# A change to a kernel

A Trainium2 kernel in raw Bass. Each change is traced through the code before it is run; then its result is given, and at the end why.

## The inputs

From the reference program:

~~~python
kernel_name = 'mk_dlrm_tower_d1_rec_r8_a0dd41'
~~~

The reference program's inputs, by name, type and shape:

~~~text
r_dense_t: float32 [2048, 256]
ids: int32 [2048, 26]
tbl_0: float32 [1000, 64]
tbl_1: float32 [1000, 64]
tbl_2: float32 [1250, 64]
tbl_3: float32 [1000, 64]
tbl_4: float32 [1250, 64]
tbl_5: float32 [125000, 64]
tbl_6: float32 [1250, 64]
tbl_7: float32 [1000, 64]
tbl_8: float32 [12500, 64]
tbl_9: float32 [1250, 64]
tbl_10: float32 [1000, 64]
tbl_11: float32 [1250, 64]
tbl_12: float32 [125000, 64]
tbl_13: float32 [1000, 64]
tbl_14: float32 [1000, 64]
tbl_15: float32 [1250, 64]
tbl_16: float32 [12500, 64]
tbl_17: float32 [125000, 64]
tbl_18: float32 [1000, 64]
tbl_19: float32 [12500, 64]
tbl_20: float32 [1250, 64]
tbl_21: float32 [1000, 64]
tbl_22: float32 [1000, 64]
tbl_23: float32 [1250, 64]
tbl_24: float32 [1000, 64]
tbl_25: float32 [1250, 64]
W_top1: float32 [768, 512]
b_top1: float32 [512]
W_top2: float32 [512, 256]
b_top2: float32 [256]
W_top3: float32 [256, 1]
L0_rec_Wd: float32 [128, 256]
L0_rec_gd: float32 [128]
L0_rec_bd: float32 [128]
L0_rec_Ws: float32 [128, 64]
L0_rec_gs: float32 [128]
L0_rec_bs: float32 [128]
L0_rec_Wsi: float32 [32, 26]
L0_rec_gsi: float32 [32]
L0_rec_bsi: float32 [32]
L0_rec_Wl: float32 [512, 528]
L0_rec_gl: float32 [512]
L0_rec_bl: float32 [512]
~~~

## The kernel

This version passes the check below. Parts that the changes do not touch are left out, as marked.

~~~python
from contextlib import ExitStack
import concourse.bass as bass
from concourse import mybir
F32 = mybir.dt.float32
I32 = mybir.dt.int32
F32R = mybir.dt.float32r
ALU = mybir.AluOpType
ACT = mybir.ActivationFunctionType
AX_X = mybir.AxisListType.X
P = 128
BATCH = 2048
N_TABLES = 26
D_SPARSE = 64
D_DENSE = 256
E = 128
PROJ = 32
MAXD = 512
DIMS_IN_USE = 384
TOP1 = 512
TOP2 = 256
EPS = 1e-5
TILES = BATCH // P
QUAD = 4
GROUPS = P // QUAD
CHUNKS = 8
GPC = GROUPS // CHUNKS
SLOTS = GPC * QUAD
ROWS = QUAD * N_TABLES
MIX_K = ROWS + 1
BLOCKS = P * N_TABLES // P // 2
ZCOLS = PROJ + 2
EXTRA = 66
CONST_ROW = 64
ZK = DIMS_IN_USE // P
DK = D_DENSE // P
BATCHES = [(0, 4), (4, 7), (7, 10), (10, 13)]
FIRST_PAIR, LAST_PAIR = 0, TILES // 2 - 1
PAIR_Q = 8
PAIR_CHUNKS = 5
PAIR_PARTS = [(0, 16, 0, 0, 0), (16, 16, 0, 1, 0), (8, 16, 8, 2, 0), (24, 8, 8, 3, 0), (24, 8, 24, 3, 64),
              (16, 16, 16, 4, 0)]
ZQ = PAIR_CHUNKS + 1
PAIR_PARTS.append((0, PROJ, PROJ, PAIR_CHUNKS, 0))
ZS_PARTS = [(0, 3), (3, ZQ)]
ZS_DMAS = [QUAD * sum(lo <= cc < hi for _, _, _, cc, _ in PAIR_PARTS) for lo, hi in ZS_PARTS]
WL_STEPS = {6: (0, 1), 7: (2,), 0: (3, 4, 5)}
def at_least(count):
    return max(count, 0) if isinstance(count, int) else count
def columns():
# ... lines 50 to 55 left out
def dlrm_tower(nc, rows, ids, row_offsets, dense, ws, mix, bs_row, gs_rows, wd, wl_pairs, wl_x, pick_p, pick_q, ident,
               cols, w1, w2, y):
    where, n_cols = columns()
    with ExitStack() as ctx:
        def sb(name, shape, dt=F32):
            return ctx.enter_context(nc.sbuf_tensor(name, shape, dt))
        def bank(name):
            return ctx.enter_context(nc.psum_tensor(name, [P, 512], F32))
        def sem(name):
            return ctx.enter_context(nc.semaphore(name))
        col = sb("col_sb", [P, n_cols])
        ident_sb = sb("ident_sb", [P, P])
# ... lines 68 to 78 left out
        wd_sb = sb("wd_sb", [P, DK, E])
# ... lines 80 to 92 left out
        w1_sb = sb("w1_sb", [P, ZK + DK, TOP1])
        w2_sb = sb("w2_sb", [P, TOP1 // P, TOP2])
        ones = sb("ones_sb", [P, 1])
        zero_one = sb("zero_one", [P, 2])
# ... lines 97 to 101 left out
        gate_dve = sb("gate_dve", [1, 1])
# ... lines 103 to 115 left out
        zs = [sb(f"zs{b}", [P, ZQ, P]) for b in range(2)]
        dense_x = [sb(f"dense_x{b}", [P, DK, P]) for b in range(2)]
        x_stats = sb("x_stats", [P, 6])
        x_mv = sb("x_mv", [P, 2])
        x_sd = sb("x_sd", [P, 1])
        x_r = sb("x_r", [P, 1])
        xn = sb("xn_sb", [P, E])
        x_t = [sb(f"x_t{b}", [P, P]) for b in range(2)]
        o_stats = sb("o_stats", [P, 6])
        o_mv = sb("o_mv", [P, 2])
        o_sd = sb("o_sd", [P, 1])
        o_r = sb("o_r", [P, 1])
        zn = sb("zn_sb", [P, DIMS_IN_USE])
        zs_hi = sb("zs_hi", [P, ZQ, P], F32R)
        zs_lo = sb("zs_lo", [P, ZQ, P], F32R)
        top_in = sb("top_in", [P, ZK + DK, P])
        h1 = sb("h1_sb", [P, TOP1 // P, P])
        h2 = sb("h2_sb", [P, TOP2 // P, P])
        y_rows = sb("y_rows", [1, TILES, P])
        p_emb = bank("p_emb")
        p_y0 = [bank(f"p_y0_{b}") for b in range(2)]
        p_y1 = [bank(f"p_y1_{b}") for b in range(2)]
        p_z = bank("p_z")
        p_out = bank("p_out")
        p_mlp = bank("p_mlp")
        def c(name, i=0, p0=0, p1=P):
            return col[p0:p1, where[name][0] + i:where[name][0] + i + 1]
        weights_in = sem("weights_in")
        late_weights_in = sem("late_weights_in")
        top_weights_in = sem("top_weights_in")
# ... lines 146 to 166 left out
        z_ready = sem("z_ready")
        zt_ready = sem("zt_ready")
        zs_in = [[sem(f"zs_in{b}_{part}") for part in range(2)] for b in range(2)]
        dense_x_in = [sem(f"dense_x_in{b}") for b in range(2)]
        dense_m_in = sem("dense_m_in")
        x_mm = sem("x_mm")
        x_sd_ready = sem("x_sd_ready")
        x_step = sem("x_step")
        xn_ready = sem("xn_ready")
        xt_tp = sem("xt_tp")
        x_ready = sem("x_ready")
        sx_mm = sem("sx_mm")
        sx_ready = sem("sx_ready")
        out_mm = sem("out_mm")
        o_step = sem("o_step")
        o_sd_ready = sem("o_sd_ready")
        zn_ready = sem("zn_ready")
        z_tp = sem("z_tp")
        z_t_ready = sem("z_t_ready")
        top1_mm = sem("top1_mm")
        zs_hi_ready = sem("zs_hi_ready")
        zs_lo_ready = sem("zs_lo_ready")
        h1_ready = sem("h1_ready")
        top2_mm = sem("top2_mm")
        h2_ready = sem("h2_ready")
        top3_mm = sem("top3_mm")
        y_ready = sem("y_ready")
# ... lines 194 to 198 left out
        mix_sum_ready = sem("mix_sum_ready")
# ... lines 200 to 203 left out
        wl_extra_ready = sem("wl_extra_ready")
        wl_hi_ready = sem("wl_hi_ready")
        wl_lo_ready = sem("wl_lo_ready")
        SMALL_LOADS, LATE_LOADS, TOP_LOADS = 9, 4, 2
        block = ctx.enter_context(nc.Block())
        def tile_no(it, b):
            return it * 2 + b
        def exists(t):
            return 0 <= t < TILES if isinstance(t, int) else True
        def is_chunk(s):
            return 0 <= s < TILES * CHUNKS if isinstance(s, int) else True
        def walk(engine, pair):
            pair(FIRST_PAIR)
            with engine.Fori(FIRST_PAIR + 1, LAST_PAIR) as it:
                pair(it)
            pair(LAST_PAIR)
            pair(LAST_PAIR + 1)
        @block.sync
        def _(sp):
            for b in range(2):
                sp.dma_start(ids_raw[:, b, :], ids[b]).then_inc(ids_in[b], 16)
            sp.dma_start(offs[:], row_offsets).then_inc(weights_in, 16)
            sp.dma_start(ws_sb[:], ws).then_inc(weights_in, 16)
            sp.dma_start(ident_sb[:], ident).then_inc(weights_in, 16)
            sp.dma_start(mix_sb[0:ROWS], mix).then_inc(weights_in, 16)
            sp.dma_start(wd_sb[:], wd).then_inc(weights_in, 16)
            sp.dma_start(dense_x[0][:], dense[0]).then_inc(dense_x_in[0], 16)
            sp.dma_start(col[:], cols).then_inc(weights_in, 16)
            sp.dma_start(gs_sb[:], gs_rows).then_inc(weights_in, 16)
            for b in range(2):
                sp.dma_start(y0s[b][ROWS:MIX_K], bs_row).then_inc(weights_in, 16)
            sp.dma_start(pick_p_sb[:], pick_p).then_inc(late_weights_in, 16)
            sp.dma_start(pick_q_sb[:], pick_q).then_inc(late_weights_in, 16)
            sp.dma_start(wlx_raw[:], wl_x).then_inc(late_weights_in, 16)
            sp.dma_start(wl_raw[:], wl_pairs).then_inc(late_weights_in, 16)
            sp.dma_start(w1_sb[:], w1).then_inc(top_weights_in, 16)
            sp.dma_start(w2_sb[:], w2).then_inc(top_weights_in, 16)
            sp.wait_ge(mix_sum_ready, 1)
            sp.dma_start(mix_sb[ROWS:MIX_K], mix_sum[:].rearrange("o (j p) -> o j p", j=QUAD)).then_inc(mix_sum_in, 16)
            def tile(it, b):
                t = tile_no(it, b)
                if exists(t - 2):
                    sp.wait_ge(top1_mm, at_least((t - 2) * 2))
                    sp.dma_start(top_in[:, ZK:ZK + DK, :], dense[t - 2]).then_inc(dense_m_in, 16)
                if exists(t + 1):
                    sp.wait_ge(x_mm, at_least(t))
                    sp.dma_start(dense_x[1 - b][:], dense[t + 1]).then_inc(dense_x_in[1 - b], 16)
                if exists(t + 2):
                    sp.wait_ge(idx_ready, at_least(t + 1))
                    sp.dma_start(ids_raw[:, b, :], ids[t + 2]).then_inc(ids_in[b], 16)
                if exists(t - 1):
                    sp.wait_ge(zt_ready, at_least(t * CHUNKS))
                    for p0, n_p, q0, cc, row in PAIR_PARTS:
                        n_q = PAIR_Q if cc < PAIR_CHUNKS else 2
                        part = 0 if cc < ZS_PARTS[0][1] else 1
                        for j in range(QUAD):
                            sp.dma_start(zs[1 - b][row:row + n_p * n_q, cc, 32 * j:32 * j + 32],
                                         zt[1 - b][32 * j + p0:32 * j + p0 + n_p, q0:q0 + n_q, :]
                                         ).then_inc(zs_in[1 - b][part], 16)
            def pair(it):
                for b in range(2):
                    tile(it, b)
            walk(sp, pair)
            sp.wait_ge(y_ready, TILES)
            sp.dma_start(y, y_rows[:]).then_inc(y_out, 16)
            sp.wait_ge(y_out, 16)
        @block.gpsimd
        def _(pool):
            def tile(it, b):
                t = tile_no(it, b)
                if not exists(t):
                    return
                pool.wait_ge(constants_set, 1)
                pool.wait_ge(idx_ready, at_least(t + 1))
                pool.wait_ge(gate_passed, at_least(t))
                nc.gpsimd.tensor_tensor(gate[:, 1:2], gate[:, 0:1], gate[:, 0:1], ALU.add).then_inc(gate_passed, 1)
                for i in range(BLOCKS):
                    for h in range(2):
                        blk = h * BLOCKS + i
                        nc.gpsimd.indirect_dma_start(
                            emb[b][:, i, h, :], None, rows,
                            bass.IndirectOffsetOnAxis(ap=idx[:, b, blk:blk + 1], axis=0),
                        ).then_inc(rows_in[b][i], 16)
            def pair(it):
                for b in range(2):
                    tile(it, b)
            walk(pool, pair)
        @block.tensor
        def _(pe):
# ... lines 293 to 299 left out
                last.then_inc(emb_tp, 1)
            def x_matmul(t, b):
                pe.wait_ge(dense_x_in[b], at_least((t - b) * 8 + 16))
                pe.wait_ge(y_ready, at_least(t - 2))
                for kc in range(DK):
                    last = nc.tensor.matmul(p_mlp[:, 0:E], dense_x[b][:, kc, :], wd_sb[:, kc, :],
                                            start=kc == 0, stop=kc == DK - 1)
                last.then_inc(x_mm, 1)
            def fold_matmul():
                pe.wait_ge(late_weights_in, 16 * LATE_LOADS)
                pe.wait_ge(fold_ready, 1)
                for cc in range(PAIR_CHUNKS):
                    nc.tensor.matmul(p_out[0:EXTRA, :], fold_z[:, cc, :], wl_raw[:, cc, :], start=cc == 0, stop=False)
                nc.tensor.matmul(p_out[0:EXTRA, :], fold_x[:], wlx_raw[:], start=False, stop=True).then_inc(fold_mm, 1)
            def wl_matmul(t, k):
                if k == 6:
                    pe.wait_ge(zs_lo_ready, at_least(2 * t + 1))
                    pe.wait_ge(zn_ready, at_least(t))
                    pe.wait_ge(wl_lo_ready, 1)
                if k == 0:
                    pe.wait_ge(zs_lo_ready, at_least(2 * t + 2))
                for cc in WL_STEPS[k]:
                    n = P if cc < PAIR_CHUNKS else EXTRA
                    for z, w in ((zs_hi, wl_hi), (zs_hi, wl_lo), (zs_lo, wl_hi)):
                        last = nc.tensor.matmul(p_out[:], z[0:n, cc, :], w[0:n, cc, :],
                                                start=cc == 0 and z is zs_hi and w is wl_hi,
                                                stop=cc == ZQ - 1 and z is zs_lo)
                if k == 0:
                    last.then_inc(out_mm, 1)
            def x_transpose(t):
                pe.wait_ge(xn_ready, at_least(t + 1))
                nc.tensor.transpose(p_mlp[:, 0:P], xn[:], ident_sb[:]).then_inc(xt_tp, 1)
            pe.wait_ge(centred, 2)
            nc.tensor.matmul(p_mlp[0:1, 0:P], ones[0:ROWS, :], mix_sb[0:ROWS].rearrange("r j p -> r (j p)"),
                             start=True, stop=True).then_inc(mix_sum_mm, 1)
            pe.wait_ge(weights_in, 16 * SMALL_LOADS)
            pe.wait_ge(mix_sum_ready, 1)
            x_matmul(0, 0)
            embed_transposes(0, 0, 0)
            pe.wait_ge(mix_sum_in, 16)
            pe.wait_ge(ws_lo_ready, 1)
            def step(it, b, k):
# ... lines 342 to 374 left out
                                                    nbuf[m][:, slot, 0:PROJ], nbuf[m][:, slot, :],
                                                    start=True, stop=True, tile_position=(0, 32 * j))
                    last.then_inc(z_ready, 1)
                if k == 0 and exists(t):
                    x_transpose(t)
                if k == 1 and exists(t):
                    pe.wait_ge(x_ready, at_least(t + 1))
                    nc.tensor.matmul(p_mlp[CONST_ROW:CONST_ROW + 2, 0:P], zero_one[:], x_t[b][:],
                                     start=True, stop=True, tile_position=(0, CONST_ROW)).then_inc(sx_mm, 1)
                if k in (6, 7) and exists(t - 1):
                    wl_matmul(t - 1, k)
                if k == 0 and exists(t - 2):
                    wl_matmul(t - 2, k)
                if k == 2 and exists(t - 2):
                    pe.wait_ge(zn_ready, at_least(t - 1))
                    if exists(t):
                        pe.wait_ge(sx_ready, at_least(t + 1))
                    else:
                        pe.wait_ge(y_ready, at_least(t - 2))
                    for kc in range(ZK):
                        last = nc.tensor.transpose(p_mlp[:, kc * P:(kc + 1) * P], zn[:, kc * P:(kc + 1) * P],
                                                   ident_sb[:])
                    last.then_inc(z_tp, 1)
                if k in (3, 4) and exists(t - 2):
                    if k == 3:
                        pe.wait_ge(z_t_ready, at_least(t - 1))
                        pe.wait_ge(dense_m_in, at_least((t - 1) * 16))
                        pe.wait_ge(top_weights_in, 16 * TOP_LOADS)
                    for mo in range(2 * (k - 3), 2 * (k - 3) + 2):
                        for kc in range(ZK + DK):
                            last = nc.tensor.matmul(p_mlp[:, mo * P:(mo + 1) * P], w1_sb[:, kc, mo * P:(mo + 1) * P],
                                                    top_in[:, kc, :], start=kc == 0, stop=kc == ZK + DK - 1)
                    last.then_inc(top1_mm, 1)
                if k == 5 and exists(t - 2):
                    pe.wait_ge(h1_ready, at_least(t - 1))
                    for mo in range(TOP2 // P):
                        for kc in range(TOP1 // P):
                            last = nc.tensor.matmul(p_mlp[:, mo * P:(mo + 1) * P], w2_sb[:, kc, mo * P:(mo + 1) * P],
                                                    h1[:, kc, :], start=kc == 0, stop=kc == TOP1 // P - 1)
                    last.then_inc(top2_mm, 1)
                if k == 6 and exists(t - 2):
                    pe.wait_ge(h2_ready, at_least(t - 1))
                    for kc in range(TOP2 // P):
                        last = nc.tensor.matmul(p_mlp[0:1, 0:P], c("w3", kc), h2[:, kc, :],
                                                start=kc == 0, stop=kc == TOP2 // P - 1)
                    last.then_inc(top3_mm, 1)
                if k == 7 and exists(t + 1):
                    x_matmul(t + 1, 1 - b)
                if k == 4 and isinstance(t, int) and t == 0:
                    fold_matmul()
            def pair(it):
                for b in range(2):
                    for k in range(CHUNKS):
                        step(it, b, k)
            walk(pe, pair)
        @block.scalar
        def _(act):
            def embed_copy(t, q):
                lo, hi = BATCHES[q]
                act.wait_ge(emb_tp, at_least(t * 4 + q + 1))
                act.wait_ge(y0_ready, at_least((t - 1) * CHUNKS + 2 * q + 3))
                nc.scalar.copy(emb_hi[:, lo * P:hi * P], p_emb[:, 0:(hi - lo) * P]).then_inc(emb_hi_ready, 1)
            def x_root(t):
                act.wait_ge(x_step, at_least(t * 3 + 2))
                nc.scalar.activation(x_sd[:], x_mv[:, 1:2], ACT.Sqrt, bias=eps[:]).then_inc(x_sd_ready, 1)
            def x_copy(t, b):
                act.wait_ge(xt_tp, at_least(t + 1))
                act.wait_ge(n_ready, at_least((t - 1) * CHUNKS))
                act.wait_ge(sx_mm, at_least(t - 1))
                nc.scalar.activation(x_t[b][:], p_mlp[:, 0:P], ACT.Identity, scale=c("gd"),
                                     bias=c("bd")).then_inc(x_ready, 1)
            act.wait_ge(constants_set, 1)
            act.wait_ge(weights_in, 16 * SMALL_LOADS)
            act.wait_ge(centred, 1)
            nc.scalar.copy(ws_hi[:], ws_sb[:]).then_inc(ws_hi_ready, 1)
            x_root(0)
            embed_copy(0, 0)
            def prepare_weights(k):
                if k == 5:
                    act.wait_ge(fold_mm, 1)
                    nc.scalar.copy(wl_extra[:], p_out[0:EXTRA, :]).then_inc(wl_extra_ready, 1)
                    act.wait_ge(wl_scaled, 1)
                    act.wait_ge(wl_extra_ready, 1)
                    for cc in range(PAIR_CHUNKS):
                        nc.scalar.copy(wl_hi[:, cc, :], wl_raw[:, cc, :])
                    nc.scalar.copy(wl_hi[0:EXTRA, PAIR_CHUNKS, :], wl_extra[:]).then_inc(wl_hi_ready, 1)
            def step(it, b, k):
                t = tile_no(it, b)
# ... lines 463 to 481 left out
                if is_chunk(s - 1):
                    m = (k - 1) % 2
                    act.wait_ge(y1_ready, at_least(s))
                    nc.scalar.activation(y1sq[:].rearrange("e s p -> e (s p)"), p_y1[m][:], ACT.Square
                                         ).then_inc(sq_ready, 1)
                if is_chunk(s - 3):
                    kz, bz = (k - 3) % CHUNKS, b if k >= 3 else 1 - b
                    act.wait_ge(z_ready, at_least(s - 2))
                    if kz == 0:
                        for part in range(2):
                            act.wait_ge(zs_in[b][part], at_least(it * (16 * ZS_DMAS[part])))
                    nc.scalar.copy(zt[bz][:, :, GPC * kz:GPC * (kz + 1)].rearrange("p q g -> p g q"),
                                   p_z[:, 0:GPC * ZCOLS].rearrange("p (g q) -> p g q", g=GPC)).then_inc(zt_ready, 1)
                if k == 0 and exists(t):
                    x_copy(t, b)
                if k == 1 and exists(t):
                    act.wait_ge(sx_mm, at_least(t + 1))
                    act.wait_ge(zs_lo_ready, at_least(2 * (t - 1)))
                    nc.scalar.activation(zs[b][CONST_ROW:CONST_ROW + 2, ZQ - 1, :],
                                         p_mlp[CONST_ROW:CONST_ROW + 2, 0:P], ACT.Identity,
                                         bias=c("one", 0, CONST_ROW, CONST_ROW + 2)).then_inc(sx_ready, 1)
                if k == 1 and exists(t - 2):
                    act.wait_ge(o_step, at_least((t - 2) * 3 + 2))
                    nc.scalar.activation(o_sd[:], o_mv[:, 1:2], ACT.Sqrt, bias=eps[:]).then_inc(o_sd_ready, 1)
                if k == 2 and exists(t - 2):
                    act.wait_ge(z_tp, at_least(t - 1))
                    for kc in range(ZK):
                        last = nc.scalar.activation(top_in[:, kc, :], p_mlp[:, kc * P:(kc + 1) * P], ACT.Identity,
                                                    scale=c("gl", kc), bias=c("bl", kc))
                    last.then_inc(z_t_ready, 1)
                if k == 4 and exists(t - 2):
                    act.wait_ge(top1_mm, at_least((t - 1) * 2))
                    for mo in range(TOP1 // P):
                        last = nc.scalar.activation(h1[:, mo, :], p_mlp[:, mo * P:(mo + 1) * P], ACT.Relu,
                                                    bias=c("b1", mo))
                    last.then_inc(h1_ready, 1)
                if k in (5, 7) and exists(t - 1):
                    part = 0 if k == 5 else 1
                    lo, hi = ZS_PARTS[part]
                    act.wait_ge(zs_in[1 - b][part], at_least((it + b) * (16 * ZS_DMAS[part])))
                    if part == 0:
                        act.wait_ge(out_mm, at_least(t - 1))
                    else:
                        act.wait_ge(sx_ready, at_least(t))
                    nc.scalar.copy(zs_hi[:, lo:hi, :], zs[1 - b][:, lo:hi, :]).then_inc(zs_hi_ready, 1)
                if k == 5 and exists(t - 2):
                    act.wait_ge(top2_mm, at_least(t - 1))
                    for mo in range(TOP2 // P):
                        last = nc.scalar.activation(h2[:, mo, :], p_mlp[:, mo * P:(mo + 1) * P], ACT.Relu,
                                                    bias=c("b2", mo))
                    last.then_inc(h2_ready, 1)
                if k == 6 and exists(t - 2):
                    act.wait_ge(top3_mm, at_least(t - 1))
                    nc.scalar.copy(y_rows[:, t - 2, :], p_mlp[0:1, 0:P]).then_inc(y_ready, 1)
                if k == 7 and exists(t + 1):
                    x_root(t + 1)
                if isinstance(t, int) and t == 0:
                    prepare_weights(k)
            def pair(it):
                for b in range(2):
                    for k in range(CHUNKS):
                        step(it, b, k)
            walk(act, pair)
        @block.vector
        def _(dve):
            def x_norm(t):
                dve.wait_ge(x_mm, at_least(t + 1))
                nc.vector.bn_stats(x_stats[:], p_mlp[:, 0:E]).then_inc(x_step, 1)
                dve.wait_ge(x_step, at_least(t * 3 + 1))
                nc.vector.memset(gate_dve[:], 0.0)
                nc.vector.bn_aggr(x_mv[:], x_stats[:]).then_inc(x_step, 1)
                dve.wait_ge(x_sd_ready, at_least(t + 1))
                nc.vector.reciprocal(x_r[:], x_sd[:]).then_inc(x_step, 1)
                dve.wait_ge(x_step, at_least(t * 3 + 3))
                dve.wait_ge(xt_tp, at_least(t))
                nc.vector.tensor_scalar(xn[:], p_mlp[:, 0:E], x_mv[:, 0:1], x_r[:], ALU.subtract, ALU.mult
                                        ).then_inc(xn_ready, 1)
            def embed_rest(t, q):
                lo, hi = BATCHES[q]
                dve.wait_ge(emb_hi_ready, at_least(t * 4 + q + 1))
                nc.vector.tensor_tensor(emb_lo[:, lo * P:hi * P], p_emb[:, 0:(hi - lo) * P],
                                        emb_hi[:, lo * P:hi * P].bitcast(F32), ALU.subtract).then_inc(emb_lo_ready, 1)
            def indices(b):
                nc.vector.tensor_tensor(idx[:, b, :], ids_raw[:, b, :], offs[:], ALU.add).then_inc(idx_ready, 1)
# ... lines 566 to 584 left out
            nc.vector.tensor_scalar(ws_mean[:], ws_mean[:], 1.0 / E, None, ALU.mult).then_inc(mean_step, 1)
            nc.vector.tensor_scalar(mix_mean[:], mix_mean[:], 1.0 / PROJ, None, ALU.mult).then_inc(mean_step, 1)
            dve.wait_ge(mean_step, 4)
            nc.vector.tensor_tensor(ws_sb[:], ws_sb[:], ws_mean[:].unsqueeze(2).to_broadcast([P, 2, E]),
                                    ALU.subtract).then_inc(centred, 1)
            nc.vector.tensor_tensor(mix_sb[0:ROWS], mix_sb[0:ROWS],
                                    mix_mean[:].unsqueeze(2).to_broadcast([ROWS, QUAD, PROJ]),
                                    ALU.subtract).then_inc(centred, 1)
            dve.wait_ge(ws_hi_ready, 1)
            nc.vector.tensor_tensor(ws_lo[:], ws_sb[:], ws_hi[:].bitcast(F32), ALU.subtract).then_inc(ws_lo_ready, 1)
            dve.wait_ge(mix_sum_mm, 1)
            nc.vector.tensor_copy(mix_sum[:], p_mlp[0:1, 0:P]).then_inc(mix_sum_ready, 1)
            x_norm(0)
            embed_rest(0, 0)
            def prepare_weights(k):
                share = col[:, where["share"][0]:where["share"][1]]
                gq = col[:, where["gq"][0]:where["gq"][1]]
                bq = col[:, where["bq"][0]:where["bq"][1]]
                if k == 2:
                    nc.vector.tensor_tensor(gain_p[:], col[:, where["gp"][0]:where["gp"][1]], share, ALU.mult
                                            ).then_inc(fold_step, 1)
                    nc.vector.tensor_tensor(offset_p[:], col[:, where["bp"][0]:where["bp"][1]], share, ALU.mult
                                            ).then_inc(fold_step, 1)
                    dve.wait_ge(fold_step, 2)
                    nc.vector.tensor_tensor(pair_gain[:], gain_p[:], gq, ALU.mult).then_inc(fold_step, 1)
                    nc.vector.tensor_tensor(sum_p[:], gain_p[:], bq, ALU.mult).then_inc(fold_step, 1)
                    nc.vector.tensor_tensor(sum_q[:], offset_p[:], gq, ALU.mult).then_inc(fold_step, 1)
                    nc.vector.tensor_tensor(sum_pq[:], offset_p[:], bq, ALU.mult).then_inc(fold_step, 1)
                    dve.wait_ge(fold_step, 6)
                    dve.wait_ge(late_weights_in, 16 * LATE_LOADS)
                    for cc in range(PAIR_CHUNKS):
                        nc.vector.tensor_scalar(fold_z[:, cc, 1:2 * PROJ:2], pick_p_sb[:, cc, :], sum_p[:, cc:cc + 1],
                                                None, ALU.mult).then_inc(fold_step, 1)
                        nc.vector.tensor_scalar(fold_z[:, cc, CONST_ROW:CONST_ROW + 1], sum_pq[:, cc:cc + 1],
                                                float(E), None, ALU.mult).then_inc(fold_step, 1)
                    dve.wait_ge(fold_step, 6 + 2 * PAIR_CHUNKS)
                    for cc in range(PAIR_CHUNKS):
                        nc.vector.scalar_tensor_tensor(fold_z[:, cc, 1:2 * PROJ:2], pick_q_sb[:, cc, :],
                                                       sum_q[:, cc:cc + 1], fold_z[:, cc, 1:2 * PROJ:2],
                                                       ALU.mult, ALU.add)
                    nc.vector.tensor_scalar(fold_x[:, 0:2 * PROJ:2], ident_sb[0:PROJ, 0:PROJ], c("gx", 0, 0, PROJ),
                                            None, ALU.mult)
                    nc.vector.tensor_copy(fold_x[:, CONST_ROW + 1:EXTRA], c("bx", 0, 0, PROJ)).then_inc(fold_ready, 1)
                if k == 5:
                    dve.wait_ge(fold_mm, 1)
                    for cc in range(PAIR_CHUNKS):
                        last = nc.vector.tensor_scalar(wl_raw[:, cc, :], wl_raw[:, cc, :], pair_gain[:, cc:cc + 1],
                                                       None, ALU.mult)
                    last.then_inc(wl_scaled, 1)
                    dve.wait_ge(wl_scaled, 1)
                    dve.wait_ge(wl_hi_ready, 1)
                    for cc in range(PAIR_CHUNKS):
                        nc.vector.tensor_tensor(wl_lo[:, cc, :], wl_raw[:, cc, :], wl_hi[:, cc, :].bitcast(F32),
                                                ALU.subtract)
                    nc.vector.tensor_tensor(wl_lo[0:EXTRA, PAIR_CHUNKS, :], wl_extra[:],
                                            wl_hi[0:EXTRA, PAIR_CHUNKS, :].bitcast(F32), ALU.subtract
                                            ).then_inc(wl_lo_ready, 1)
            def step(it, b, k):
                t = tile_no(it, b)
                s = t * CHUNKS + k
                if is_chunk(s - 2):
# ... lines 646 to 653 left out
                    dve.wait_ge(sd1_ready, at_least(s - 1))
                    nc.vector.reciprocal(r1[:], sd1[:]).then_inc(r1_ready, 1)
                    dve.wait_ge(r1_ready, at_least(s - 1))
                    nc.vector.tensor_tensor(nbuf[m][:, :, 0:PROJ],
# ... lines 658 to 661 left out
                    embed_rest(t, (k + 1) // 2)
                if k == 7 and exists(t + 1):
                    embed_rest(t + 1, 0)
                if is_chunk(s):
                    m = k % 2
                    dve.wait_ge(sd0_ready, at_least(s + 1))
                    nc.vector.reciprocal(r0[:, m, :], sd0[:, m, :]).then_inc(r0_ready, 1)
                    dve.wait_ge(r0_ready, at_least(s + 1))
                    dve.wait_ge(y1_ready, at_least(s - 1))
# ... lines 671 to 674 left out
                if is_chunk(s - 1):
                    dve.wait_ge(sq_ready, at_least(s))
                    nc.vector.reduce_sum(v1[:], y1sq[:], axis=AX_X).then_inc(v1_ready, 1)
                if k == 7 and exists(t + 1):
                    x_norm(t + 1)
                if k == 6 and exists(t + 2):
                    dve.wait_ge(ids_in[b], at_least((it + 2) * 16))
                    dve.wait_ge(emb_tp, at_least(t * 4 + 4))
                    indices(b)
                if k == 1 and exists(t - 2):
                    dve.wait_ge(out_mm, at_least(t - 1))
                    nc.vector.bn_stats(o_stats[:], p_out[:]).then_inc(o_step, 1)
                    dve.wait_ge(o_step, at_least((t - 2) * 3 + 1))
                    nc.vector.memset(gate_dve[:], 0.0)
                    nc.vector.bn_aggr(o_mv[:], o_stats[:]).then_inc(o_step, 1)
                    dve.wait_ge(o_sd_ready, at_least(t - 1))
                    nc.vector.reciprocal(o_r[:], o_sd[:]).then_inc(o_step, 1)
                    dve.wait_ge(o_step, at_least((t - 1) * 3))
                    nc.vector.tensor_scalar(zn[:], p_out[:, 0:DIMS_IN_USE], o_mv[:, 0:1], o_r[:],
                                            ALU.subtract, ALU.mult).then_inc(zn_ready, 1)
                if k in (5, 7) and exists(t - 1):
                    part = 0 if k == 5 else 1
                    lo, hi = ZS_PARTS[part]
                    dve.wait_ge(zs_hi_ready, at_least(2 * (t - 1) + part + 1))
                    nc.vector.tensor_tensor(zs_lo[:, lo:hi, :], zs[1 - b][:, lo:hi, :],
                                            zs_hi[:, lo:hi, :].bitcast(F32), ALU.subtract).then_inc(zs_lo_ready, 1)
                if isinstance(t, int) and t == 0:
                    prepare_weights(k)
            def pair(it):
                for b in range(2):
                    for k in range(CHUNKS):
                        step(it, b, k)
            walk(dve, pair)
def lay_out(inputs):
# ... lines 709 to 730 left out
    out["bs_row"] = np.tile(w["bs"], GPC).reshape(1, GPC, E)
    out["gs_rows"] = np.tile(w["gs"], (ROWS, 1))
# ... lines 733 to 750 left out
    out["cols"] = np.concatenate([
# ... lines 752 to 754 left out
        np.tile(w["gsi"], QUAD)[:, None], np.tile(w["bsi"], QUAD)[:, None],
        np.eye(P, dtype=np.float32)[:, CONST_ROW:CONST_ROW + 1]], axis=1)
# ... lines 757 to 760 left out
def kernel(**inputs):
# ... lines 762 to 766 left out
    for name, a in lay_out(inputs).items():
        arrays[f"in_{name}"] = a
        args[name] = nc.dram_tensor(f"in_{name}", a.shape, mybir.dt.from_np(a.dtype), kind="ExternalInput").ap()
    y = nc.dram_tensor("out_y", (1, TILES, P), F32, kind="ExternalOutput").ap()
# ... lines 771 to 775 left out
~~~

## The check

Each version is built for the chip and then run in the instruction-level simulator with its race detector on. The run must end, and the outputs must be finite and agree with the reference within bounds. A version can fail by a data race, a semaphore race, a deadlock, NaN or inf, wrong values, a read of memory that it has not written, or a refusal by the build. The simulator fills memory that was never written with NaN and refuses most reads of bytes that still belong to an earlier tile. The race detector takes semaphore waits and drains, with what follows from them, as order. Queue order serves between TensorE's matmuls and transposes, except in the row-tile case below; on another engine it does not order a compute instruction's write after an earlier compute instruction's read, whatever the distance. It also counts as data races, when nothing orders them, two engines on one PSUM bank and 32-partition quadrant, reads included; two matmuls from different row tiles of one tiling mode into one bank and quadrant; and two Pool instructions in which different Q7 cores both read or both write the same 16 partitions, the cores being counted from each operand's start partition. A wait on an engine's compute instruction covers its earlier compute instructions. Most reads of SBUF or PSUM bytes last written under another tensor's name are refused, padding included.

## Change 1, to the kernel above

~~~diff
--- before.py
+++ after.py
@@ -34,7 +34,7 @@
 ZK = DIMS_IN_USE // P
 DK = D_DENSE // P
 BATCHES = [(0, 4), (4, 7), (7, 10), (10, 13)]
-FIRST_PAIR, LAST_PAIR = 0, TILES // 2 - 1
+LAST_PAIR = TILES // 2 - 1
 PAIR_Q = 8
 PAIR_CHUNKS = 5
 PAIR_PARTS = [(0, 16, 0, 0, 0), (16, 16, 0, 1, 0), (8, 16, 8, 2, 0), (24, 8, 8, 3, 0), (24, 8, 24, 3, 64),
@@ -43,7 +43,9 @@
 PAIR_PARTS.append((0, PROJ, PROJ, PAIR_CHUNKS, 0))
 ZS_PARTS = [(0, 3), (3, ZQ)]
 ZS_DMAS = [QUAD * sum(lo <= cc < hi for _, _, _, cc, _ in PAIR_PARTS) for lo, hi in ZS_PARTS]
-WL_STEPS = {6: (0, 1), 7: (2,), 0: (3, 4, 5)}
+WL_STEPS = {0: (0, 1), 1: (2, 3), 2: (4, 5)}
+TOP1_PAIRS = [(mo, kc) for mo in range(TOP1 // P) for kc in range(ZK + DK)]
+TOP1_STEPS = {5: TOP1_PAIRS[:7], 6: TOP1_PAIRS[7:14], 7: TOP1_PAIRS[14:]}
 def at_least(count):
     return max(count, 0) if isinstance(count, int) else count
 def columns():
@@ -137,6 +139,7 @@
         p_y1 = [bank(f"p_y1_{b}") for b in range(2)]
         p_z = bank("p_z")
         p_out = bank("p_out")
+        p_x = p_out[:, 0:P]
         p_mlp = bank("p_mlp")
         def c(name, i=0, p0=0, p1=P):
             return col[p0:p1, where[name][0] + i:where[name][0] + i + 1]
@@ -213,11 +216,13 @@
         def is_chunk(s):
             return 0 <= s < TILES * CHUNKS if isinstance(s, int) else True
         def walk(engine, pair):
-            pair(FIRST_PAIR)
-            with engine.Fori(FIRST_PAIR + 1, LAST_PAIR) as it:
+            pair(0)
+            pair(1)
+            with engine.Fori(2, LAST_PAIR) as it:
                 pair(it)
             pair(LAST_PAIR)
             pair(LAST_PAIR + 1)
+            pair(LAST_PAIR + 2)
         @block.sync
         def _(sp):
             for b in range(2):
@@ -243,7 +248,7 @@
             def tile(it, b):
                 t = tile_no(it, b)
                 if exists(t - 2):
-                    sp.wait_ge(top1_mm, at_least((t - 2) * 2))
+                    sp.wait_ge(top1_mm, at_least(t - 2))
                     sp.dma_start(top_in[:, ZK:ZK + DK, :], dense[t - 2]).then_inc(dense_m_in, 16)
                 if exists(t + 1):
                     sp.wait_ge(x_mm, at_least(t))
@@ -300,23 +305,29 @@
                 last.then_inc(emb_tp, 1)
             def x_matmul(t, b):
                 pe.wait_ge(dense_x_in[b], at_least((t - b) * 8 + 16))
-                pe.wait_ge(y_ready, at_least(t - 2))
+                if not isinstance(t, int) or t >= 3:
+                    pe.wait_ge(zn_ready, t - 2)
+                elif t > 0:
+                    pe.wait_ge(wl_extra_ready, 1)
                 for kc in range(DK):
-                    last = nc.tensor.matmul(p_mlp[:, 0:E], dense_x[b][:, kc, :], wd_sb[:, kc, :],
+                    last = nc.tensor.matmul(p_x, dense_x[b][:, kc, :], wd_sb[:, kc, :],
                                             start=kc == 0, stop=kc == DK - 1)
                 last.then_inc(x_mm, 1)
             def fold_matmul():
                 pe.wait_ge(late_weights_in, 16 * LATE_LOADS)
                 pe.wait_ge(fold_ready, 1)
+                pe.wait_ge(sx_ready, 1)
                 for cc in range(PAIR_CHUNKS):
                     nc.tensor.matmul(p_out[0:EXTRA, :], fold_z[:, cc, :], wl_raw[:, cc, :], start=cc == 0, stop=False)
                 nc.tensor.matmul(p_out[0:EXTRA, :], fold_x[:], wlx_raw[:], start=False, stop=True).then_inc(fold_mm, 1)
             def wl_matmul(t, k):
-                if k == 6:
+                if k == 0:
+                    sums = min(t + 3, TILES) if isinstance(t, int) else t + 3
+                    pe.wait_ge(sx_ready, sums)
                     pe.wait_ge(zs_lo_ready, at_least(2 * t + 1))
                     pe.wait_ge(zn_ready, at_least(t))
                     pe.wait_ge(wl_lo_ready, 1)
-                if k == 0:
+                if k == 1:
                     pe.wait_ge(zs_lo_ready, at_least(2 * t + 2))
                 for cc in WL_STEPS[k]:
                     n = P if cc < PAIR_CHUNKS else EXTRA
@@ -324,17 +335,22 @@
                         last = nc.tensor.matmul(p_out[:], z[0:n, cc, :], w[0:n, cc, :],
                                                 start=cc == 0 and z is zs_hi and w is wl_hi,
                                                 stop=cc == ZQ - 1 and z is zs_lo)
-                if k == 0:
+                if k == 2:
                     last.then_inc(out_mm, 1)
             def x_transpose(t):
-                pe.wait_ge(xn_ready, at_least(t + 1))
-                nc.tensor.transpose(p_mlp[:, 0:P], xn[:], ident_sb[:]).then_inc(xt_tp, 1)
+                pe.wait_ge(xn_ready, t + 1)
+                nc.tensor.transpose(p_x, xn[:], ident_sb[:]).then_inc(xt_tp, 1)
+            def x_sum(t, b):
+                pe.wait_ge(x_ready, t + 1)
+                nc.tensor.matmul(p_out[CONST_ROW:CONST_ROW + 2, 0:P], zero_one[:], x_t[b][:],
+                                 start=True, stop=True, tile_position=(0, CONST_ROW)).then_inc(sx_mm, 1)
             pe.wait_ge(centred, 2)
             nc.tensor.matmul(p_mlp[0:1, 0:P], ones[0:ROWS, :], mix_sb[0:ROWS].rearrange("r j p -> r (j p)"),
                              start=True, stop=True).then_inc(mix_sum_mm, 1)
             pe.wait_ge(weights_in, 16 * SMALL_LOADS)
-            pe.wait_ge(mix_sum_ready, 1)
             x_matmul(0, 0)
+            x_transpose(0)
+            x_sum(0, 0)
             embed_transposes(0, 0, 0)
             pe.wait_ge(mix_sum_in, 16)
             pe.wait_ge(ws_lo_ready, 1)
@@ -375,52 +391,45 @@
                                                     nbuf[m][:, slot, 0:PROJ], nbuf[m][:, slot, :],
                                                     start=True, stop=True, tile_position=(0, 32 * j))
                     last.then_inc(z_ready, 1)
-                if k == 0 and exists(t):
-                    x_transpose(t)
-                if k == 1 and exists(t):
-                    pe.wait_ge(x_ready, at_least(t + 1))
-                    nc.tensor.matmul(p_mlp[CONST_ROW:CONST_ROW + 2, 0:P], zero_one[:], x_t[b][:],
-                                     start=True, stop=True, tile_position=(0, CONST_ROW)).then_inc(sx_mm, 1)
-                if k in (6, 7) and exists(t - 1):
-                    wl_matmul(t - 1, k)
-                if k == 0 and exists(t - 2):
+                if k < 3 and exists(t - 2):
                     wl_matmul(t - 2, k)
-                if k == 2 and exists(t - 2):
-                    pe.wait_ge(zn_ready, at_least(t - 1))
-                    if exists(t):
-                        pe.wait_ge(sx_ready, at_least(t + 1))
-                    else:
-                        pe.wait_ge(y_ready, at_least(t - 2))
-                    for kc in range(ZK):
-                        last = nc.tensor.transpose(p_mlp[:, kc * P:(kc + 1) * P], zn[:, kc * P:(kc + 1) * P],
-                                                   ident_sb[:])
-                    last.then_inc(z_tp, 1)
-                if k in (3, 4) and exists(t - 2):
-                    if k == 3:
-                        pe.wait_ge(z_t_ready, at_least(t - 1))
-                        pe.wait_ge(dense_m_in, at_least((t - 1) * 16))
-                        pe.wait_ge(top_weights_in, 16 * TOP_LOADS)
-                    for mo in range(2 * (k - 3), 2 * (k - 3) + 2):
-                        for kc in range(ZK + DK):
-                            last = nc.tensor.matmul(p_mlp[:, mo * P:(mo + 1) * P], w1_sb[:, kc, mo * P:(mo + 1) * P],
-                                                    top_in[:, kc, :], start=kc == 0, stop=kc == ZK + DK - 1)
-                    last.then_inc(top1_mm, 1)
-                if k == 5 and exists(t - 2):
-                    pe.wait_ge(h1_ready, at_least(t - 1))
+                if k == 3 and exists(t - 3):
+                    pe.wait_ge(h1_ready, at_least(t - 2))
                     for mo in range(TOP2 // P):
                         for kc in range(TOP1 // P):
                             last = nc.tensor.matmul(p_mlp[:, mo * P:(mo + 1) * P], w2_sb[:, kc, mo * P:(mo + 1) * P],
                                                     h1[:, kc, :], start=kc == 0, stop=kc == TOP1 // P - 1)
                     last.then_inc(top2_mm, 1)
-                if k == 6 and exists(t - 2):
-                    pe.wait_ge(h2_ready, at_least(t - 1))
+                if k == 4 and exists(t - 3):
+                    pe.wait_ge(h2_ready, at_least(t - 2))
                     for kc in range(TOP2 // P):
                         last = nc.tensor.matmul(p_mlp[0:1, 0:P], c("w3", kc), h2[:, kc, :],
                                                 start=kc == 0, stop=kc == TOP2 // P - 1)
                     last.then_inc(top3_mm, 1)
+                if k == 4 and exists(t - 2):
+                    pe.wait_ge(zn_ready, at_least(t - 1))
+                    pe.wait_ge(y_ready, at_least(t - 2))
+                    for kc in range(ZK):
+                        last = nc.tensor.transpose(p_mlp[:, kc * P:(kc + 1) * P], zn[:, kc * P:(kc + 1) * P],
+                                                   ident_sb[:])
+                    last.then_inc(z_tp, 1)
+                if k >= 5 and exists(t - 2):
+                    if k == 5:
+                        pe.wait_ge(z_t_ready, at_least(t - 1))
+                        pe.wait_ge(dense_m_in, at_least((t - 1) * 16))
+                        pe.wait_ge(top_weights_in, 16 * TOP_LOADS)
+                    for mo, kc in TOP1_STEPS[k]:
+                        last = nc.tensor.matmul(p_mlp[:, mo * P:(mo + 1) * P], w1_sb[:, kc, mo * P:(mo + 1) * P],
+                                                top_in[:, kc, :], start=kc == 0, stop=kc == ZK + DK - 1)
+                    if k == 7:
+                        last.then_inc(top1_mm, 1)
+                if k == 5 and exists(t + 1):
+                    x_matmul(t + 1, 1 - b)
+                if k == 6 and exists(t + 1):
+                    x_transpose(t + 1)
                 if k == 7 and exists(t + 1):
-                    x_matmul(t + 1, 1 - b)
-                if k == 4 and isinstance(t, int) and t == 0:
+                    x_sum(t + 1, 1 - b)
+                if k == 3 and isinstance(t, int) and t == 0:
                     fold_matmul()
             def pair(it):
                 for b in range(2):
@@ -441,16 +450,24 @@
                 act.wait_ge(xt_tp, at_least(t + 1))
                 act.wait_ge(n_ready, at_least((t - 1) * CHUNKS))
                 act.wait_ge(sx_mm, at_least(t - 1))
-                nc.scalar.activation(x_t[b][:], p_mlp[:, 0:P], ACT.Identity, scale=c("gd"),
+                nc.scalar.activation(x_t[b][:], p_x, ACT.Identity, scale=c("gd"),
                                      bias=c("bd")).then_inc(x_ready, 1)
+            def x_sum_copy(t, b):
+                act.wait_ge(sx_mm, t + 1)
+                act.wait_ge(zs_lo_ready, at_least(2 * (t - 1)))
+                nc.scalar.activation(zs[b][CONST_ROW:CONST_ROW + 2, ZQ - 1, :],
+                                     p_out[CONST_ROW:CONST_ROW + 2, 0:P], ACT.Identity,
+                                     bias=c("one", 0, CONST_ROW, CONST_ROW + 2)).then_inc(sx_ready, 1)
             act.wait_ge(constants_set, 1)
             act.wait_ge(weights_in, 16 * SMALL_LOADS)
             act.wait_ge(centred, 1)
             nc.scalar.copy(ws_hi[:], ws_sb[:]).then_inc(ws_hi_ready, 1)
             x_root(0)
+            x_copy(0, 0)
+            x_sum_copy(0, 0)
             embed_copy(0, 0)
             def prepare_weights(k):
-                if k == 5:
+                if k == 4:
                     act.wait_ge(fold_mm, 1)
                     nc.scalar.copy(wl_extra[:], p_out[0:EXTRA, :]).then_inc(wl_extra_ready, 1)
                     act.wait_ge(wl_scaled, 1)
@@ -492,31 +509,34 @@
                             act.wait_ge(zs_in[b][part], at_least(it * (16 * ZS_DMAS[part])))
                     nc.scalar.copy(zt[bz][:, :, GPC * kz:GPC * (kz + 1)].rearrange("p q g -> p g q"),
                                    p_z[:, 0:GPC * ZCOLS].rearrange("p (g q) -> p g q", g=GPC)).then_inc(zt_ready, 1)
-                if k == 0 and exists(t):
-                    x_copy(t, b)
-                if k == 1 and exists(t):
-                    act.wait_ge(sx_mm, at_least(t + 1))
-                    act.wait_ge(zs_lo_ready, at_least(2 * (t - 1)))
-                    nc.scalar.activation(zs[b][CONST_ROW:CONST_ROW + 2, ZQ - 1, :],
-                                         p_mlp[CONST_ROW:CONST_ROW + 2, 0:P], ACT.Identity,
-                                         bias=c("one", 0, CONST_ROW, CONST_ROW + 2)).then_inc(sx_ready, 1)
-                if k == 1 and exists(t - 2):
+                if k == 0 and exists(t - 3):
+                    act.wait_ge(top1_mm, at_least(t - 2))
+                    for mo in range(TOP1 // P):
+                        last = nc.scalar.activation(h1[:, mo, :], p_mlp[:, mo * P:(mo + 1) * P], ACT.Relu,
+                                                    bias=c("b1", mo))
+                    last.then_inc(h1_ready, 1)
+                if k == 3 and exists(t - 2):
                     act.wait_ge(o_step, at_least((t - 2) * 3 + 2))
                     nc.scalar.activation(o_sd[:], o_mv[:, 1:2], ACT.Sqrt, bias=eps[:]).then_inc(o_sd_ready, 1)
-                if k == 2 and exists(t - 2):
+                if k == 3 and exists(t - 3):
+                    act.wait_ge(top2_mm, at_least(t - 2))
+                    for mo in range(TOP2 // P):
+                        last = nc.scalar.activation(h2[:, mo, :], p_mlp[:, mo * P:(mo + 1) * P], ACT.Relu,
+                                                    bias=c("b2", mo))
+                    last.then_inc(h2_ready, 1)
+                if k == 4 and exists(t - 3):
+                    act.wait_ge(top3_mm, at_least(t - 2))
+                    nc.scalar.copy(y_rows[:, t - 3, :], p_mlp[0:1, 0:P]).then_inc(y_ready, 1)
+                if k == 5 and exists(t + 1):
+                    x_root(t + 1)
+                if k == 4 and exists(t - 2):
                     act.wait_ge(z_tp, at_least(t - 1))
                     for kc in range(ZK):
                         last = nc.scalar.activation(top_in[:, kc, :], p_mlp[:, kc * P:(kc + 1) * P], ACT.Identity,
                                                     scale=c("gl", kc), bias=c("bl", kc))
                     last.then_inc(z_t_ready, 1)
-                if k == 4 and exists(t - 2):
-                    act.wait_ge(top1_mm, at_least((t - 1) * 2))
-                    for mo in range(TOP1 // P):
-                        last = nc.scalar.activation(h1[:, mo, :], p_mlp[:, mo * P:(mo + 1) * P], ACT.Relu,
-                                                    bias=c("b1", mo))
-                    last.then_inc(h1_ready, 1)
-                if k in (5, 7) and exists(t - 1):
-                    part = 0 if k == 5 else 1
+                if k in (6, 7) and exists(t - 1):
+                    part = k - 6
                     lo, hi = ZS_PARTS[part]
                     act.wait_ge(zs_in[1 - b][part], at_least((it + b) * (16 * ZS_DMAS[part])))
                     if part == 0:
@@ -524,17 +544,10 @@
                     else:
                         act.wait_ge(sx_ready, at_least(t))
                     nc.scalar.copy(zs_hi[:, lo:hi, :], zs[1 - b][:, lo:hi, :]).then_inc(zs_hi_ready, 1)
-                if k == 5 and exists(t - 2):
-                    act.wait_ge(top2_mm, at_least(t - 1))
-                    for mo in range(TOP2 // P):
-                        last = nc.scalar.activation(h2[:, mo, :], p_mlp[:, mo * P:(mo + 1) * P], ACT.Relu,
-                                                    bias=c("b2", mo))
-                    last.then_inc(h2_ready, 1)
-                if k == 6 and exists(t - 2):
-                    act.wait_ge(top3_mm, at_least(t - 1))
-                    nc.scalar.copy(y_rows[:, t - 2, :], p_mlp[0:1, 0:P]).then_inc(y_ready, 1)
+                if k == 6 and exists(t + 1):
+                    x_copy(t + 1, 1 - b)
                 if k == 7 and exists(t + 1):
-                    x_root(t + 1)
+                    x_sum_copy(t + 1, 1 - b)
                 if isinstance(t, int) and t == 0:
                     prepare_weights(k)
             def pair(it):
@@ -544,18 +557,31 @@
             walk(act, pair)
         @block.vector
         def _(dve):
-            def x_norm(t):
+            def x_statistics(t):
                 dve.wait_ge(x_mm, at_least(t + 1))
-                nc.vector.bn_stats(x_stats[:], p_mlp[:, 0:E]).then_inc(x_step, 1)
+                nc.vector.bn_stats(x_stats[:], p_x).then_inc(x_step, 1)
                 dve.wait_ge(x_step, at_least(t * 3 + 1))
                 nc.vector.memset(gate_dve[:], 0.0)
                 nc.vector.bn_aggr(x_mv[:], x_stats[:]).then_inc(x_step, 1)
+            def x_norm(t):
                 dve.wait_ge(x_sd_ready, at_least(t + 1))
                 nc.vector.reciprocal(x_r[:], x_sd[:]).then_inc(x_step, 1)
                 dve.wait_ge(x_step, at_least(t * 3 + 3))
                 dve.wait_ge(xt_tp, at_least(t))
-                nc.vector.tensor_scalar(xn[:], p_mlp[:, 0:E], x_mv[:, 0:1], x_r[:], ALU.subtract, ALU.mult
+                nc.vector.tensor_scalar(xn[:], p_x, x_mv[:, 0:1], x_r[:], ALU.subtract, ALU.mult
                                         ).then_inc(xn_ready, 1)
+            def out_statistics(t):
+                dve.wait_ge(out_mm, at_least(t + 1))
+                nc.vector.bn_stats(o_stats[:], p_out[:]).then_inc(o_step, 1)
+                dve.wait_ge(o_step, at_least(t * 3 + 1))
+                nc.vector.memset(gate_dve[:], 0.0)
+                nc.vector.bn_aggr(o_mv[:], o_stats[:]).then_inc(o_step, 1)
+            def out_norm(t):
+                dve.wait_ge(o_sd_ready, at_least(t + 1))
+                nc.vector.reciprocal(o_r[:], o_sd[:]).then_inc(o_step, 1)
+                dve.wait_ge(o_step, at_least(t * 3 + 3))
+                nc.vector.tensor_scalar(zn[:], p_out[:, 0:DIMS_IN_USE], o_mv[:, 0:1], o_r[:],
+                                        ALU.subtract, ALU.mult).then_inc(zn_ready, 1)
             def embed_rest(t, q):
                 lo, hi = BATCHES[q]
                 dve.wait_ge(emb_hi_ready, at_least(t * 4 + q + 1))
@@ -594,6 +620,7 @@
             nc.vector.tensor_tensor(ws_lo[:], ws_sb[:], ws_hi[:].bitcast(F32), ALU.subtract).then_inc(ws_lo_ready, 1)
             dve.wait_ge(mix_sum_mm, 1)
             nc.vector.tensor_copy(mix_sum[:], p_mlp[0:1, 0:P]).then_inc(mix_sum_ready, 1)
+            x_statistics(0)
             x_norm(0)
             embed_rest(0, 0)
             def prepare_weights(k):
@@ -625,7 +652,7 @@
                     nc.vector.tensor_scalar(fold_x[:, 0:2 * PROJ:2], ident_sb[0:PROJ, 0:PROJ], c("gx", 0, 0, PROJ),
                                             None, ALU.mult)
                     nc.vector.tensor_copy(fold_x[:, CONST_ROW + 1:EXTRA], c("bx", 0, 0, PROJ)).then_inc(fold_ready, 1)
-                if k == 5:
+                if k == 4:
                     dve.wait_ge(fold_mm, 1)
                     for cc in range(PAIR_CHUNKS):
                         last = nc.vector.tensor_scalar(wl_raw[:, cc, :], wl_raw[:, cc, :], pair_gain[:, cc:cc + 1],
@@ -662,6 +689,10 @@
                     embed_rest(t, (k + 1) // 2)
                 if k == 7 and exists(t + 1):
                     embed_rest(t + 1, 0)
+                if k == 4 and exists(t - 2):
+                    out_norm(t - 2)
+                if k == 6 and exists(t + 1):
+                    x_norm(t + 1)
                 if is_chunk(s):
                     m = k % 2
                     dve.wait_ge(sd0_ready, at_least(s + 1))
@@ -675,25 +706,16 @@
                 if is_chunk(s - 1):
                     dve.wait_ge(sq_ready, at_least(s))
                     nc.vector.reduce_sum(v1[:], y1sq[:], axis=AX_X).then_inc(v1_ready, 1)
-                if k == 7 and exists(t + 1):
-                    x_norm(t + 1)
+                if k == 5 and exists(t + 1):
+                    x_statistics(t + 1)
                 if k == 6 and exists(t + 2):
                     dve.wait_ge(ids_in[b], at_least((it + 2) * 16))
                     dve.wait_ge(emb_tp, at_least(t * 4 + 4))
                     indices(b)
-                if k == 1 and exists(t - 2):
-                    dve.wait_ge(out_mm, at_least(t - 1))
-                    nc.vector.bn_stats(o_stats[:], p_out[:]).then_inc(o_step, 1)
-                    dve.wait_ge(o_step, at_least((t - 2) * 3 + 1))
-                    nc.vector.memset(gate_dve[:], 0.0)
-                    nc.vector.bn_aggr(o_mv[:], o_stats[:]).then_inc(o_step, 1)
-                    dve.wait_ge(o_sd_ready, at_least(t - 1))
-                    nc.vector.reciprocal(o_r[:], o_sd[:]).then_inc(o_step, 1)
-                    dve.wait_ge(o_step, at_least((t - 1) * 3))
-                    nc.vector.tensor_scalar(zn[:], p_out[:, 0:DIMS_IN_USE], o_mv[:, 0:1], o_r[:],
-                                            ALU.subtract, ALU.mult).then_inc(zn_ready, 1)
-                if k in (5, 7) and exists(t - 1):
-                    part = 0 if k == 5 else 1
+                if k == 3 and exists(t - 2):
+                    out_statistics(t - 2)
+                if k in (6, 7) and exists(t - 1):
+                    part = k - 6
                     lo, hi = ZS_PARTS[part]
                     dve.wait_ge(zs_hi_ready, at_least(2 * (t - 1) + part + 1))
                     nc.vector.tensor_tensor(zs_lo[:, lo:hi, :], zs[1 - b][:, lo:hi, :],
~~~

### Trace

1. Hunks in order.
- `FIRST_PAIR` goes; `WL_STEPS` becomes {0:(0,1), 1:(2,3), 2:(4,5)}; `TOP1_STEPS` splits 20 (mo, kc) pairs 7/7/6.
- `p_x = p_out[:, 0:P]`: the x chain moves from bank p_mlp to bank p_out.
- `walk`: pairs 0 and 1, Fori(2, 7), then pairs 7, 8, 9.
- SP: the top1_mm wait becomes t-2.
- PE: new waits in x_matmul, fold_matmul and wl_matmul; x_transpose and x_sum move; fold at k=3; the top layers are re-timed; wait `mix_sum_ready` goes.
- ACT: x_copy at k=6, x_sum_copy at k=7, h1 at k=0, o root and h2 at k=3, y and z copies at k=4, zs_hi at k=6/7, weights at k=4.
- DVE: x_norm and the output norm are each split in two; zs_lo at k=6/7; weights at k=4.

2. Walk bounds. The Fori body has t = 4..13, so t-3 >= 1 and t+2 <= 15: every symbolic `exists` is true. Pair 8 gives t=16,17; pair 9 gives t=18,19. The last output, `y_rows[:, t - 3, :]` at t=18, is row 15. y_ready reaches 16, which SP awaits.

3. Prologue. PE: x_matmul(0), then x_transpose(0) on xn_ready 1, then x_sum(0) on x_ready 1. DVE: x_statistics(0) on x_mm 1, x_norm(0) on x_sd_ready 1. ACT: x_root on x_step 2, x_copy on xt_tp 1 (`n_ready` clamps to 0), x_sum_copy on sx_mm 1. No wait points backwards. zero_one: ACT awaited constants_set before raising x_ready, so PE reads it afterwards. Any fill of zs on DVE in the omitted prologue precedes xn_ready, and therefore the write to `zs[0]`.

4. Removed `pe.wait_ge(mix_sum_ready, 1)`: does p_mlp lose its guard? x_matmul(0) now writes p_out, and the next printed p_mlp write is at t=2. PE still waits `mix_sum_in` 16, whose DMA SP issues after mix_sum_ready. Covered.

5. Fold at t=0. fold_matmul at k=3 overwrites p_out after sx_ready 1, the last reader of x tile 0. fold_ready comes from DVE k=2. ACT k=4 copies wl_extra on fold_mm; x_matmul(1) at k=5 waits wl_extra_ready 1. ACT then awaits wl_scaled from DVE's k=4, and DVE awaits wl_hi_ready from ACT's k=4 only after scaling. Both sit at the end of their steps, so no cycle is formed.

6. p_out in a middle tile, t=6.
- wl_matmul(4,0) waits sx_ready 7: x_sum_copy(6), issued at ACT tile 5 k=7. zn_ready 4 is zn of tile 3.
- k=2 makes out_mm 5. DVE k=3 out_statistics(4) waits 5; ACT k=3 waits o_step 14, and 4*3+2 = 14. out_norm(4) at k=4 waits o_step 15 and gives zn_ready 5.
- x_matmul(7) at k=5 waits zn_ready 7-2 = 5. x_transpose(7) waits xn_ready 8, after both DVE reads. x_sum(7) waits x_ready 8, after the ACT read.
- wl_matmul(5,0) in tile 7 waits sx_ready 8.

Every change of user in this bank has a wait. The groups do not interleave: wl occupies k=0..2, x k=5..7, so `first_mm` of x_sum on quadrant 2 clears no open sum.

7. The early exception: x_matmul(2), at t=1 k=5, waits only wl_extra_ready 1. Does it race with x_sum_copy(1), ACT step 7, in the same bank? Printed DVE code makes n of chunk s-2 after `sd1_ready` s-1. PE's z matmuls read nbuf, and ACT at step s awaits z of chunk s-3. By PE step 13 the z work involves chunk 10 or so, whose sd1 activation is at or beyond ACT step 10, after step 7. The exact PE waits on nbuf and emb_hi are in the omitted lines, but those reads need them. A wait on an engine's compute instruction covers its earlier compute instructions, so the copy is ordered.

8. Last tiles. wl_matmul(14) at t=16 waits sx_ready min(17,16) = 16, which is reachable, and zn_ready 14. wl_matmul(15) waits 16 and 15. No unreachable count.

9. p_mlp at tile t. ACT k=0 reads top1 of t-3 on top1_mm t-2, raised at PE tile t-1 k=7. PE k=3 waits h1_ready t-2 before overwriting; top3 waits h2_ready t-2; the transposes wait y_ready t-2; top1 waits z_t_ready t-1. At t=6 the counts are all 4, then 5 for z_t_ready. top1 pairs run in order, so mo=1 spans k=5 and k=6 with one group open. The Trainium skill's PSUM page says a second `first_mm` clears the bank's bits; here the preceding group is complete, so no sum is lost.

10. SBUF reuse.
- h1 is rewritten after top1_mm, later on PE than top2 of the preceding tile. top_in's z half is rewritten after z_tp, its dense half after top1_mm t-2.
- zn is rewritten after out_mm t-1, later on PE than its previous transposes. xn waits xt_tp. x_t waits sx_mm t'-1 and n_ready (t'-1)*8.
- zs_hi part 0 waits out_mm t-1, after wl of t-2. Chunk 3 is used at k=1, after zs_lo_ready 2t'+2.

11. zs constant rows. x_sum_copy(t+1) writes zs[1-b], which zs_hi(t-1) on ACT and zs_lo(t-1) on DVE have just read at k=7. It waits zs_lo_ready 2t, reached only by part 1 of t-1; DVE got there through zs_hi_ready 2t, so ACT's own read is also complete. Could this wait deadlock? The zs_hi copy precedes x_sum_copy in ACT's step, and DVE's k=7 needs nothing later. The rows are 64:66 of chunk 5, while the DMA fills rows 0:64 there.

12. Cycles across steps. DVE k=5 statistics need PE k=5; ACT k=5 root needs them; DVE k=6 norm needs the root; PE k=6 transpose needs xn; ACT k=6 copy needs the transpose; PE k=7 needs the copy. PE k=4 transposes need out_norm at DVE k=4, which needs ACT k=3, which needs DVE's end of k=3 and PE k=2. ACT copies y before awaiting z_tp, matching PE's order of top3 before the transposes. All edges point forwards. SP's tile t needs top1_mm t-2, from PE tile t-1.

13. Statistics. Splitting x_norm leaves three x_step increments a tile; x_mv is read after x_sd_ready, itself after x_step 3t+2. x_stats is rewritten on x_mm, which PE raises after the previous xn_ready.

14. No fault is found. The riskiest new access is x_matmul(2) on p_out after x_sum_copy(1), closed through the z and sd1 chain of step 7; in the loop the changes between wl and x in p_out are closed by `pe.wait_ge(sx_ready, sums)` and `pe.wait_ge(zn_ready, t - 2)`. The forecast is a pass.

Verdict before the run: it passes the check (chance of passing: 83 in 100).

### Result

The version passed the check.

## Why change 1 passed

A near version failed with a data race:

~~~text
PsumBankConflict: PSUM bank conflict (core 0): Activation READ(p_z) and the earlier PE WRITE(p_z) both use PSUM bank 5, partitions 0-31, and nothing orders them: the earlier instruction is PE instruction #95 and engine Activation is only synchronized with PE instructions through #93.
Prior Instruction I-1208 :  PE Matmult out=[dt.float32@p_z_set+256:[[512, 128], [1, 128]]] in=[dt.float32@wd_sb_set+128:[[256, 128], [1, 128]], dt.float32@dense_x1_set+128:[[256, 128], [1, 128]]] start_tensor_calc=False stop_tensor_calc=True tile_size=(128, 128) tile_position=(0, 0)  update:S[x_mm]++1
[cut]
~~~

From that version to this one (the hunks that bear on the fault; 11 others are left out):

~~~diff
--- before.py
+++ after.py
@@ -139,6 +139,6 @@
         p_y1 = [bank(f"p_y1_{b}") for b in range(2)]
         p_z = bank("p_z")
-        p_x = p_z[:, 256:256 + P]
         p_out = bank("p_out")
+        p_x = p_out[:, 0:P]
         p_mlp = bank("p_mlp")
         def c(name, i=0, p0=0, p1=P):
@@ -306,5 +306,8 @@
             def x_matmul(t, b):
                 pe.wait_ge(dense_x_in[b], at_least((t - b) * 8 + 16))
-                pe.wait_ge(sx_ready, at_least(t))
+                if not isinstance(t, int) or t >= 3:
+                    pe.wait_ge(zn_ready, t - 2)
+                elif t > 0:
+                    pe.wait_ge(wl_extra_ready, 1)
                 for kc in range(DK):
                     last = nc.tensor.matmul(p_x, dense_x[b][:, kc, :], wd_sb[:, kc, :],
@@ -314,4 +317,5 @@
                 pe.wait_ge(late_weights_in, 16 * LATE_LOADS)
                 pe.wait_ge(fold_ready, 1)
+                pe.wait_ge(sx_ready, 1)
                 for cc in range(PAIR_CHUNKS):
                     nc.tensor.matmul(p_out[0:EXTRA, :], fold_z[:, cc, :], wl_raw[:, cc, :], start=cc == 0, stop=False)
@@ -319,4 +323,6 @@
             def wl_matmul(t, k):
                 if k == 0:
+                    sums = min(t + 3, TILES) if isinstance(t, int) else t + 3
+                    pe.wait_ge(sx_ready, sums)
                     pe.wait_ge(zs_lo_ready, at_least(2 * t + 1))
                     pe.wait_ge(zn_ready, at_least(t))
@@ -400,6 +407,4 @@
                                                 start=kc == 0, stop=kc == TOP2 // P - 1)
                     last.then_inc(top3_mm, 1)
-                if k == 4 and exists(t + 1):
-                    x_matmul(t + 1, 1 - b)
                 if k == 4 and exists(t - 2):
                     pe.wait_ge(zn_ready, at_least(t - 1))
@@ -419,7 +424,11 @@
                     if k == 7:
                         last.then_inc(top1_mm, 1)
+                if k == 5 and exists(t + 1):
+                    x_matmul(t + 1, 1 - b)
                 if k == 6 and exists(t + 1):
                     x_transpose(t + 1)
-                if k == 4 and isinstance(t, int) and t == 0:
+                if k == 7 and exists(t + 1):
+                    x_sum(t + 1, 1 - b)
+                if k == 3 and isinstance(t, int) and t == 0:
                     fold_matmul()
             def pair(it):
~~~

The rule comes from the check and from the Trainium skill's PSUM page: two engines on one bank and 32-partition quadrant need an order, even for disjoint columns.

In the near version `p_x = p_z[:, 256:256 + P]`. The message names the `x_mm` matmul, reading `dense_x1`, against an Activation read of `p_z`. That read is the `zt` copy of columns 0:136 (`GPC * ZCOLS`), likely the one after `x_matmul(1)`. It waits only on `z_ready`, which covered PE through #93, while the x matmul is #95. The z matmuls and the copy recur at every chunk, so an x chain in that bank always has such a neighbour.

`p_x = p_out[:, 0:P]` removes the pairing. The new sharer of `p_out` works in separate phases: wl at k=0..2, output statistics and norm at k=3 and 4, x at k=5..7. In the loop `pe.wait_ge(zn_ready, t - 2)` holds `x_matmul(t)` until DVE's last read of the previous output. `pe.wait_ge(sx_ready, sums)` holds wl until ACT's last read of x. At tile 6 these counts are 5 and 7. At the start, `sx_ready` 1 guards the fold and `wl_extra_ready` 1 guards `x_matmul(1)`. The most exposed place is `x_matmul(2)`, which has no direct wait for `x_sum_copy(1)`.

On a chip. No chip run of this version is shown, and a pass in the simulator leaves that open.

The trace in hindsight. The forecast was right. Step 6 decided it: its counts for tile 6 (`sx_ready` 7, `zn_ready` 5, `out_mm` 5, `o_step` 14 and 15) recompute correctly. Step 7 rested on left-out lines and a guess, "chunk 10 or so"; the pass settles in the simulator that `x_matmul(2)` is ordered after `x_sum_copy(1)`, though not by which unseen wait. The trace never says why the x chain could not share `p_z`; the near run supplies that.

To carry over. When a chain moves into another PSUM bank, list every engine's accesses to that bank, disjoint columns included, and find for each change of user a wait that covers the last access, with the first trips, where a different wait applies, checked separately.
